# A change to a kernel

A Trainium2 kernel in raw Bass. Each change is traced through the code before it is run; then its result is given, and at the end why.

## The inputs

From the reference program:

~~~python
kernel_name = 'mk_gnn_ffn_d4_gnn_r32_f22b5f'
~~~

The reference program's inputs, by name, type and shape:

~~~text
x: float32 [3125, 256]
src: int32 [50000]
dst: int32 [50000]
edge_attr_5: float32 [50000, 5]
edge_weight: float32 [50000]
node_type_19: int32 [3125]
L0_gnn_W_qkv: float32 [256, 768]
L0_gnn_b_qkv: float32 [768]
L0_gnn_W_out: float32 [512, 256]
L0_gnn_b_out: float32 [256]
L0_ffn_Wr: float32 [256, 8]
L0_ffn_br: float32 [8]
L0_ffn_W1: float32 [8, 256, 256]
L0_ffn_b1: float32 [8, 256]
L0_ffn_g1: float32 [8, 256]
L0_ffn_be1: float32 [8, 256]
L0_ffn_m1: float32 [8, 256]
L0_ffn_v1: float32 [8, 256]
L0_ffn_W2: float32 [8, 256, 256]
L0_ffn_b2: float32 [8, 256]
L0_ffn_g2: float32 [8, 256]
L0_ffn_be2: float32 [8, 256]
L0_ffn_m2: float32 [8, 256]
L0_ffn_v2: float32 [8, 256]
L0_ffn_Wo: float32 [8, 256, 256]
L0_ffn_bo: float32 [8, 256]
L1_gnn_W1l: float32 [512, 256]
L1_gnn_b1: float32 [512]
L1_gnn_W1r: float32 [512, 256]
L1_gnn_W2l: float32 [256, 512]
L1_gnn_b2: float32 [256]
L1_gnn_W2r: float32 [256, 512]
L1_ffn_attention_mask: float32 [8, 1, 1, 128]
L1_ffn_wr: float32 [256, 1]
L1_ffn_br: float32 [1]
L1_ffn_w1: float32 [256, 1024]
L1_ffn_b1: float32 [1024]
L1_ffn_w2: float32 [1024, 256]
L1_ffn_b2: float32 [256]
L2_gnn_Wk: float32 [19, 256, 192]
L2_gnn_bk: float32 [19, 192]
L2_gnn_Wq: float32 [19, 256, 192]
L2_gnn_bq: float32 [19, 192]
L2_gnn_Wv: float32 [19, 256, 192]
L2_gnn_bv: float32 [19, 192]
L2_gnn_Wa: float32 [19, 512, 256]
L2_gnn_ba: float32 [19, 256]
L2_gnn_gamma: float32 [19, 256]
L2_gnn_beta: float32 [19, 256]
L2_gnn_w_time: float32 [32]
L2_gnn_b_time: float32 [32]
L2_ffn_sW1: float32 [256, 256]
L2_ffn_sb1: float32 [256]
L2_ffn_sW2: float32 [256, 128]
L2_ffn_sb2: float32 [128]
L2_ffn_sW3: float32 [128, 256]
L2_ffn_sb3: float32 [256]
L2_ffn_eW1: float32 [4, 256, 128]
L2_ffn_eb1: float32 [4, 128]
L2_ffn_eW2: float32 [4, 128, 64]
L2_ffn_eb2: float32 [4, 64]
L2_ffn_eW3: float32 [4, 64, 256]
L2_ffn_eb3: float32 [4, 256]
L2_ffn_gW: float32 [256, 4]
L2_ffn_gb: float32 [4]
L3_gnn_weight: float32 [256, 256]
L3_ffn_weight: float32 [256, 256]
L3_ffn_bias: float32 [256]
~~~

## The kernel

This version passes the check below. Parts that the changes do not touch are left out, as marked.

~~~python
import numpy as np
from contextlib import ExitStack
import concourse.bass as bass
from concourse import mybir
F32 = mybir.dt.float32
I32 = mybir.dt.int32
U32 = mybir.dt.uint32
BF16 = mybir.dt.bfloat16
ALU = mybir.AluOpType
ACT = mybir.ActivationFunctionType
AXX = mybir.AxisListType.X
P = 128
N = 3125
NT = -(-N // P)
NP = NT * P
D = 256
GT = 5
NG = NT // GT
GR = GT * P
HR = GR // 2
E = 50000
CH = 8
# ... lines 23 to 30 stand in the diff
LO, OTHER, TB, TA, TC, WGT, KEY = range(7)
BIG = 1.0e30
LN_EPS = 1e-5
BN_EPS = 1e-3
def ds(start, size):
    return bass.ds(start, size)
class Phase:
    def __init__(self, nc, name):
        self.nc, self.name, self.stack, self.numbers = nc, name, ExitStack(), []
    def __enter__(self):
        return self
    def __exit__(self, *a):
        self.stack.__exit__(*a)
# ... lines 44 to 51 left out
    def sem(self, name):
        s = self.stack.enter_context(self.nc.semaphore(f"{self.name}_{name}"))
# ... lines 54 to 59 left out
    def sb(self, name, shape, dt=F32):
        return self.stack.enter_context(self.nc.sbuf_tensor(f"{self.name}_{name}", shape, dt))
    def ps(self, name, shape, dt=F32):
        return self.stack.enter_context(self.nc.psum_tensor(f"{self.name}_{name}", shape, dt))
    def block(self):
        return self.stack.enter_context(self.nc.Block())
def make_constants(nc, c):
    with Phase(nc, "const") as ph:
        made, cut, i_int = ph.sem("made"), ph.sem("cut"), ph.sem("i_int")
        row_i = ph.sb("row_i", [P, ST], I32)
# ... lines 70 to 72 left out
        def _(pool):
            nc.gpsimd.memset(c["ident"][:], 0.0).then_inc(made, 1)
            nc.gpsimd.memset(c["ones"][:], 1.0).then_inc(made, 1)
            nc.gpsimd.iota(row_i[:], [[1, ST]], base=0, channel_multiplier=0).then_inc(i_int, 1)
# ... lines 77 to 92 left out
def sort_edges(nc, c, io, slots, degree, starts):
    keys = ("dst", "src")
    with Phase(nc, "sort") as ph:
        loaded, filled, blank_made = ph.sem("loaded"), ph.sem("filled"), ph.sem("blank")
        split, floated, zeroed = ph.sem("split"), ph.sem("floated"), ph.sem("zeroed")
        hot = ph.sems("hot", 2)
        counted = ph.sems("counted", 2)
        total, t1, t2, ended = ph.sem("total"), ph.sem("t1"), ph.sem("t2"), ph.sem("ended")
# ... lines 101 to 110 left out
        blank = ph.sb("blank", [P, ST, PW])
# ... lines 112 to 115 left out
        small = ph.sb("small", [NT, 2, 8])
        small_i = ph.sb("small_i", [NT, 2, 2], I32)
        incl = ph.sb("incl", [NT, 2, P])
        past = ph.sb("past", [NT, ST])
        i25 = c["iota"][:, 0:NT]
        i128 = c["iota"][:, 0:P]
        with ph.nc.psum_tensor("sort_hist", [NT, 2, 512], F32) as hist, \
                ph.nc.psum_tensor("sort_misc", [P, 2, 512], F32) as misc, ph.nc.Block() as block:
            @block.sync
            def _(sp):
# ... lines 126 to 130 left out
                for k in range(2):
                    sp.dma_start(slots[k].rearrange("(p t) w -> p t w", t=ST), blank[:]).then_inc(filled, 16)
# ... lines 133 to 152 left out
            def _(dve):
                dve.wait_ge(loaded, 64)
                for k in range(2):
                    nc.vector.tensor_scalar(hi_i[k][:], key_i[k][:], 7, None, ALU.logical_shift_right)
# ... lines 157 to 165 left out
                with nc.vector.Fori(0, NCH) as it:
                    for k in range(2):
# ... lines 168 to 171 left out
                        nc.vector.tensor_tensor(
                            hot_lo[k][:], i128.unsqueeze(1).to_broadcast([P, CH, P]),
                            lo[k][:, ds(it * CH, CH)].unsqueeze(2).to_broadcast([P, CH, P]),
                            ALU.is_equal).then_inc(hot[k], 1)
                dve.wait_ge(total, 1)
                for k in range(2):
                    nc.vector.tensor_copy(count[k][:, 1, :], hist[:, k, 0:P]).then_inc(t1, 1)
                dve.wait_ge(t1, 2)
                for k in range(2):
                    nc.vector.tensor_reduce(small[:, k, 0:1], count[k][:, 1, :], AXX, ALU.add)
# ... lines 182 to 203 stand in the diff
                dve.wait_ge(t1, 11)
                for k in range(2):
                    nc.vector.tensor_scalar(starts[k][:], incl[:, k, :], small[:, k, 5:6], None,
                                            ALU.add)
                for k in range(2):
                    if k:
                        dve.wait_ge(total, 3)
                    nc.vector.tensor_scalar(past[:], c["iota"][0:NT, :], small[:, k, 4:5], None,
                                            ALU.is_ge).then_inc(ended, 1)
                    dve.wait_ge(total, 3 + k)
                    nc.vector.tensor_scalar(c["block_f"][k][:], misc[:, k, 0:ST], float(NT - 1), None,
                                            ALU.min).then_inc(t1, 1)
                    dve.wait_ge(t1, 12 + k)
                    nc.vector.tensor_copy(c["block_i"][k][:], c["block_f"][k][:])
                nc.vector.tensor_copy(degree[:], misc[:, 0, 500 - NT:500])
            @block.tensor
            def _(pe):
# ... lines 221 to 223 left out
                with nc.tensor.Fori(0, NCH) as it:
                    for k in range(2):
                        pe.wait_ge(hot[k], it + 1)
# ... lines 227 to 234 left out
                nc.tensor.matmul(misc[0:NT, 0, 0:2], c["before_row"][0:NT, 0:NT], small[:, :, 2],
                                 start=True, stop=True).then_inc(total, 1)
                pe.wait_ge(t1, 8)
                nc.tensor.transpose(misc[:, 0, 500 - NT:500], count[0][:, 1, :], c["ident"][0:NT, 0:NT])
                for k in range(2):
                    pe.wait_ge(ended, k + 1)
                    nc.tensor.matmul(misc[:, k, 0:ST], c["ones"][0:NT, :], past[:],
                                     start=True, stop=True).then_inc(total, 1)
        row = [ph.sb(f"row{k}", [P, CH * P], I32) for k in range(2)]
# ... lines 244 to 265 left out
        hist8 = ph.ps("hist8", [NT, CH * P])
        look = ph.ps("look", [P, CH * P])
        turn = ph.ps("turn", [NT, CH * P], BF16)
        block = ph.block()
        @block.sync
        def _(sp):
            with nc.sync.Fori(0, NCH) as it:
                for k in range(2):
                    sp.wait_ge(ranked[k], it)
                    sp.dma_start(row[k][:], io[keys[k] + "_r"][ds(it * (CH * P), CH * P)]
                                 .partition_broadcast(P)).then_inc(row_in[k], 16)
        @block.vector
        def _(dve):
# ... lines 279 to 281 left out
            with nc.vector.Fori(0, NCH) as it:
                for k in range(2):
# ... lines 284 to 293 left out
                    for j in range(CH):
                        last = nc.vector.scalar_tensor_tensor(
                            junk[:, j * P:(j + 1) * P], row[k][:, j * P:(j + 1) * P], key[k][:, ds(it * CH + j, 1)],
# ... lines 297 to 318 left out
                    nc.vector.tensor_scalar(pos_i[k][:, :, 2], pos_i[k][:, :, 0], 7, None,
                                            ALU.logical_shift_right).then_inc(s2[k], 1)
# ... lines 321 to 368 left out
        def _(pool):
# ... lines 370 to 379 left out
            for k in range(2):
                pool.wait_ge(scattered[k], NCH * CH * 16)
def turn_slot_rows(nc, c, slots, lo_rows, key_rows):
    TQ = ST // 4
    with Phase(nc, "turn") as ph:
# ... lines 385 to 392 left out
        def _(sp):
            for k in range(2):
                sp.dma_start(slot[k][:], slots[k].rearrange("(p t) w -> p t w", t=ST)).then_inc(loaded, 16)
# ... lines 396 to 446 left out
class Group:
    def __init__(self, ph, c, src, name="g", pT=None, scale=None, ahead=None):
# ... lines 449 to 454 left out
    def normalise(self, dve, it):
        dve.wait_ge(self.turned, it)
        for j in range(GT):
            i = it * GT + j
            row = self.src[:, ds(i, 1), 0:D].rearrange("p a b -> p (a b)")
# ... lines 460 to 486 left out
def rowof(t, i):
    return t[:, ds(i, 1), :].rearrange("p a b -> p (a b)")
def attention_inputs(nc, c, io, X, q_rows, kv_table):
    with Phase(nc, "qkv") as ph:
# ... lines 491 to 510 left out
        def _(dve):
            dve.wait_ge(loaded, 32)
            with nc.vector.Fori(0, NG) as it:
                g.normalise(dve, it)
                for j in range(GT):
# ... lines 516 to 521 left out
                    nc.vector.tensor_tensor(rowof(X, i), rowof(X, i), bias[:, 0:D], ALU.add).then_inc(moved, 1)
# ... lines 523 to 546 left out
def attention_scores(nc, c, slots, lo_rows, q_rows, kv_table, v_stream, scores, blocks):
    H, DH = 8, D // 8
    with Phase(nc, "score") as ph:
        slot = ph.sb("slot", [P, ST + 2 * U, PW])
        lo_row = ph.sb("lo_row", [P, 2, U * P])
        hotT = ph.sb("hotT", [P, 2, U, P])
# ... lines 553 to 555 left out
        q = [ph.ps(f"q{u}", [P, U, D]) for u in range(2)]
        loaded, started = ph.sem("loaded"), ph.sem("started")
        row_in, picked, hot = ph.sems("row_in", 2), ph.sems("picked", 2), ph.sems("hot", 2)
        gathered, asked, mult = ph.gather_sems(2), ph.sems("asked", 2), ph.sems("mult", 2)
# ... lines 560 to 563 left out
        def _(sp):
            sp.dma_start(slot[:, 0:ST, :], slots.rearrange("(p t) w -> p t w", t=ST)).then_inc(loaded, 16)
            with nc.sync.Fori(0, NU // 2) as it:
                for u in range(2):
                    sp.wait_ge(hot[u], it)
# ... lines 569 to 589 left out
        def _(dve):
            dve.wait_ge(loaded, 16)
            nc.vector.memset(slot[:, ST:, :], 0.0).then_inc(started, 1)
# ... lines 593 to 598 left out
            with nc.vector.Fori(0, NU // 2) as it:
                for u in range(2):
                    dve.wait_ge(row_in[u], it * 16 + 16)
                    dve.wait_ge(asked[u], it)
                    nc.vector.tensor_scalar(hotT[:, u, :, :].rearrange("p a b -> p (a b)"), lo_row[:, u, :],
                                            c["iota_p"][:], None, ALU.is_equal).then_inc(hot[u], 1)
# ... lines 605 to 616 left out
        @block.tensor
        def _(pe):
            with nc.tensor.Fori(0, NU // 2) as it:
                for u in range(2):
                    nb = load_blocks(nc.tensor, blocks, it * 2 + u)
# ... lines 622 to 639 stand in the diff
        key = ph.sb("key", [P, L])
        neg = ph.sb("neg", [P, L + 1])
        top = ph.sb("top", [P, L])
        tin = ph.sb("tin", [P, S, P])
        j_sel, h_sel = ph.sb("j_sel", [P, J]), ph.sb("h_sel", [P, P])
# ... lines 645 to 651 left out
        pt = [ph.ps(f"pt{s}", [P, P]) for s in range(S)]
        pall = ph.ps("pall", [P, 4 * J])
# ... lines 654 to 665 left out
        def _(dve):
# ... lines 667 to 677 left out
            nc.vector.tensor_scalar(ints[:, 1, P + 1:P + 2], ints[:, 0, P:P + 1], H.bit_length() - 1, None,
                                    ALU.logical_shift_right).then_inc(step, 1)
# ... lines 680 to 760 left out
def attention_values(nc, c, name, slots, v_stream, ex, blocks, agg, H, VW):
    W = D + H
    with Phase(nc, name) as ph:
        slot = ph.sb("slot", [P, ST, PW])
# ... lines 765 to 771 stand in the diff
        block = ph.block()
        @block.sync
        def _(sp):
            sp.dma_start(slot[:], slots.rearrange("(p t) w -> p t w", t=ST)).then_inc(loaded, 16)
# ... lines 776 to 781 left out
        def _(act):
            with nc.scalar.Fori(0, NU // 2) as it:
                for u in range(2):
                    act.wait_ge(summed[u], it)
                    last = nc.scalar.copy(
                        msg[:, u, :, VW:VW + H],
                        ex[:, ds((it * 2 + u) * (U * H), U * H)].rearrange("p (j h) -> p j h", h=H))
                    if VW < D:
                        act.wait_ge(v_in[u], it * 16 + 16)
                        last = nc.scalar.copy(msg[:, u, :, VW + H:W], v[:, u, :, VW:D])
                    last.then_inc(tailed[u], 1)
        @block.vector
        def _(dve):
            def make(it, u):
                dve.wait_ge(summed[u], it)
                nc.vector.tensor_tensor(
                    hot[:, u, :, :], c["iota"][:, 0:P].unsqueeze(1).to_broadcast([P, U, P]),
# ... lines 799 to 801 left out
                nc.vector.tensor_tensor(
                    msg[:, u, :, 0:VW].rearrange("p j (h d) -> p j h d", h=H),
                    v[:, u, :, 0:VW].rearrange("p j (h d) -> p j h d", h=H),
                    ex[:, ds((it * 2 + u) * (U * H), U * H)].rearrange("p (j h) -> p j h", h=H)
                    .unsqueeze(3).to_broadcast([P, U, H, VW // H]), ALU.mult).then_inc(scaled[u], 1)
# ... lines 807 to 820 stand in the diff
            for u in range(2):
                make(0, u)
            with nc.vector.Fori(0, NU // 2 - 1) as it:
                for u in range(2):
# ... lines 825 to 828 left out
        @block.tensor
        def _(pe):
            with nc.tensor.Fori(0, NU // 2) as it:
                for u in range(2):
# ... lines 833 to 842 stand in the diff
    with Phase(nc, "attn_out") as ph:
        w = ph.sb("w", [P, 2, D])
        msg = ph.sb("msg", [P, GT, D])
        den = ph.sb("den", [P, NT, H])
        rec = ph.sb("rec", [P, NT, H])
        mT = ph.sb("mT", [P, GT, 2, P])
        pT = ph.ps("pT", [P, GT, 512])
        prod = ph.ps("prod", [P, 3, 512])
        loaded, clipped, recd, made = ph.sem("loaded"), ph.sem("clipped"), ph.sem("recd"), ph.sem("made")
        turned, copied, done, added = ph.sem("turned"), ph.sem("copied"), ph.sem("done"), ph.sem("added")
# ... lines 853 to 857 left out
        def _(dve):
            nc.vector.tensor_scalar(den[:], agg[:, :, D:D + H], 1e-20, None, ALU.max).then_inc(clipped, 1)
# ... lines 860 to 862 left out
            with nc.vector.Fori(0, NG) as it:
                dve.wait_ge(turned, it * GT)
                for j in range(GT):
                    i = it * GT + j
                    nc.vector.tensor_tensor(
                        msg[:, j, :].rearrange("p (h d) -> p h d", h=H),
                        agg[:, ds(i, 1), 0:D].rearrange("p a (h d) -> p (a h) d", h=H),
                        rec[:, ds(i, 1), :].rearrange("p a h -> p (a h)").unsqueeze(2)
                        .to_broadcast([P, H, D // H]), ALU.mult).then_inc(made, 1)
                for j in range(GT):
                    i = it * GT + j
                    dve.wait_ge(done, i + 1)
                    nc.vector.tensor_tensor(rowof(X, i), rowof(X, i), prod[:, j % 3, 0:D],
                                            ALU.add).then_inc(added, 1)
        @block.tensor
        def _(pe):
            pe.wait_ge(loaded, 16)
            with nc.tensor.Fori(0, NG) as it:
                for j in range(GT):
                    pe.wait_ge(made, it * GT + j + 1)
                    pe.wait_ge(copied, it * GT + j)
                    for h in range(2):
                        last = nc.tensor.transpose(pT[:, j, h * P:(h + 1) * P], msg[:, j, h * P:(h + 1) * P],
                                                   c["ident"][:])
                    last.then_inc(turned, 1)
                for j in range(GT):
                    pe.wait_ge(copied, it * GT + j + 1)
                    pe.wait_ge(added, it * GT + max(j - 2, 0))
# ... lines 891 to 901 left out
class Products:
    def __init__(self, ph, jobs, g):
        self.nc, self.jobs = ph.nc, jobs
        self.hp = ph.ps("hp", [P, 4, 512])
        self.yp = [ph.ps("yp", [P, 512])[:, 0:D], g.pT[:, 2, 0:D]]
# ... lines 907 to 910 left out
    def multiply(self, pe, it, before=None):
# ... lines 912 to 955 left out
    def __init__(self, ph, c, g, experts, w, bias_row, extra=0):
# ... lines 957 to 991 left out
        base = it * steps
# ... lines 993 to 1034 left out
def expert_layers(nc, c, io, X):
    NE, M = 8, 2
    with Phase(nc, "moe0") as outer:
        s1, t1, s2, t2 = (outer.sb(k, [P, NE * M]) for k in ("s1", "t1", "s2", "t2"))
        batch_norm_terms(nc, c, "bn1", io, ["F0b1", "F0g1", "F0be1", "F0m1", "F0v1"], s1, t1)
        batch_norm_terms(nc, c, "bn2", io, ["F0b2", "F0g2", "F0be2", "F0m2", "F0v2"], s2, t2)
        with Phase(nc, "moe0_") as ph:
# ... lines 1042 to 1052 left out
            def take_bias(j):
                return lambda it, y: nc.vector.tensor_tensor(rowof(X, it * GT + j), rowof(X, it * GT + j), y, ALU.add)
            def take_expert(j, e):
                def take(it, y):
                    nc.vector.wait_ge(pr.taken, it * (GT * (NE + 1)) + GT * e + j + 1)
                    return nc.vector.scalar_tensor_tensor(
                        rowof(X, it * GT + j), y, gate.wt[:, j, e:e + 1], rowof(X, it * GT + j), ALU.mult, ALU.add)
# ... lines 1060 to 1063 left out
            for what, e in order:
# ... lines 1065 to 1069 left out
                w, x, h, s, b = (w1, g.xT, h1, s1, t1) if what == "first" else (w2, h1, h2, s2, t2)
# ... lines 1071 to 1116 left out
                    pe.sem_inc(g.used, 1)
def aggregate(nc, c, name, slots, table, blocks, agg, weighted):
    R = 4
    with Phase(nc, name) as ph:
        slot = ph.sb("slot", [P, ST + R * U, PW])
# ... lines 1122 to 1128 stand in the diff
        block = ph.block()
        @block.sync
        def _(sp):
            sp.dma_start(slot[:, 0:ST, :], slots.rearrange("(p t) w -> p t w", t=ST)).then_inc(loaded, 16)
        @block.scalar
# ... lines 1134 to 1146 left out
        def _(pool):
            with nc.gpsimd.Fori(0, NU // R) as it:
                for u in range(R):
# ... lines 1150 to 1152 left out
                    for j in range(U):
                        pool.indirect_dma_start(
                            out=row[:, u, j, :], out_offset=None, in_=table,
# ... lines 1156 to 1158 left out
        def _(dve):
            def make(n, u):
                dve.wait_ge(summed[u], n)
                for j in range(U):
                    t = (n * R + u) * U + j
                    last = nc.vector.tensor_scalar(
                        hot[:, u, j, :], c["iota"][:, 0:P], slot[:, ds(t, 1), LO],
                        slot[:, ds(t, 1), WGT] if weighted else None, ALU.is_equal,
                        ALU.mult if weighted else ALU.bypass)
                last.then_inc(made[u], 1)
# ... lines 1169 to 1179 stand in the diff
            dve.wait_ge(cleared, 2)
            make(0, 0)
            with nc.vector.Fori(0, NU // R - 1) as it:
                for u in range(R):
# ... lines 1184 to 1188 left out
                add(NU // R - 1, u)
        @block.tensor
        def _(pe):
            with nc.tensor.Fori(0, NU // R) as it:
# ... lines 1193 to 1202 stand in the diff
        xn = ph.sb("xn", [P, GT, D])
        normed, stored = ph.sem("normed"), ph.sems("stored", GT)
        block = ph.block()
        @block.vector
        def _(dve):
            with nc.vector.Fori(0, NG) as it:
                for j in range(GT):
                    i = it * GT + j
                    dve.wait_ge(stored[j], it * 16)
                    nc.vector.tensor_scalar(xn[:, j, :], rowof(X, i), c["mean"][:, ds(i, 1)],
# ... lines 1213 to 1222 left out
def sage_layers(nc, c, io, X, agg, degree, inv_deg, z_table):
    M = 4
    with Phase(nc, "sage") as ph:
        g = Group(ph, c, X)
        m = Group(ph, c, agg, "m", pT=g.pT, scale=inv_deg, ahead=g)
# ... lines 1228 to 1242 left out
        def take_x(j):
            def take(it, y):
                nc.vector.wait_ge(biased, it * GT + j + 1)
                return nc.vector.tensor_tensor(rowof(X, it * GT + j), rowof(X, it * GT + j), y, ALU.add)
# ... lines 1247 to 1266 left out
        def _(dve):
            dve.wait_ge(loaded, 64)
            nc.vector.tensor_scalar(inv_deg[:], degree[:], 1.0, None, ALU.max).then_inc(clipped, 1)
# ... lines 1270 to 1272 left out
            with nc.vector.Fori(0, NG) as it:
# ... lines 1274 to 1276 left out
                for j in range(GT):
                    nc.vector.tensor_tensor(rowof(X, it * GT + j), rowof(X, it * GT + j), b2[:], ALU.add
# ... lines 1279 to 1298 left out
def add_scaled(nc, name, X, agg, scale):
    with Phase(nc, name) as ph:
        block = ph.block()
        @block.vector
        def _(dve):
            with nc.vector.Fori(0, NT) as i:
                nc.vector.scalar_tensor_tensor(rowof(X, i), agg[:, ds(i, 1), 0:D].rearrange("p a b -> p (a b)"),
                                               scale[:, ds(i, 1)], rowof(X, i), ALU.mult, ALU.add)
def choose_tokens(nc, c, io, X, row_dram, chosen):
    TOP = int(0.5 * N) - 1
    LAST = N - (NT - 1) * P
    with Phase(nc, "choose") as ph:
# ... lines 1311 to 1317 left out
        part = ph.sb("part", [P, NT, 4])
# ... lines 1319 to 1333 left out
        def _(dve):
# ... lines 1335 to 1366 left out
            nc.vector.tensor_reduce(rank[:], part[:], AXX, ALU.add).then_inc(step, 1)
# ... lines 1368 to 1377 left out
def chosen_ffn(nc, c, io, X, chosen):
    M = 8
# ... lines 1380 to 1430 left out
def mixture_ffn(nc, c, io, X):
    NE, K = 4, 2
# ... lines 1433 to 1561 left out
def row_product(nc, c, io, name, X, weight, take_to_dram=None, bias=None):
# ... lines 1563 to 1615 left out
def add_relu(nc, name, X, agg):
    with Phase(nc, name) as ph:
        block = ph.block()
        @block.vector
        def _(dve):
            with nc.vector.Fori(0, NT) as i:
                nc.vector.scalar_tensor_tensor(rowof(X, i), agg[:, ds(i, 1), 0:D].rearrange("p a b -> p (a b)"),
                                               0.0, rowof(X, i), ALU.max, ALU.add)
TY = 19
TT = 45
TG = TT // GT
PROJ, TD, H2 = 192, 32, 4
DK = (PROJ + TD) // H2
# ... lines 1629 to 1632 left out
def sort_nodes(nc, c, io, X, pos_i, type_i, xs):
    with Phase(nc, "nodes") as ph:
        ty_i, ty = ph.sb("ty_i", [P, NT], I32), ph.sb("ty", [P, NT])
        hot, incl, tmp = ph.sb("hot", [P, TY, NT]), ph.sb("incl", [P, TY, NT]), ph.sb("tmp", [P, TY, NT])
# ... lines 1637 to 1656 left out
        def _(dve):
# ... lines 1658 to 1680 left out
            V.tensor_scalar(num_i[:, 1, :], num_i[:, 0, :], 7, None, ALU.logical_shift_right).then_inc(step, 1)
# ... lines 1682 to 1695 left out
            V.tensor_scalar(tt[:], tt[:], float(TY - 1), None, ALU.min).then_inc(step, 1)
            dve.wait_ge(step, 12)
            V.tensor_copy(type_i[:], tt[:])
            V.tensor_tensor(tmp[:], tmp[:], hot[:], ALU.mult).then_inc(step, 1)
# ... lines 1700 to 1725 left out
def type_projections(nc, c, io, type_i, xs, kvq_s):
    with Phase(nc, "typed") as ph:
# ... lines 1728 to 1734 left out
        with Phase(nc, "typed_q") as pq:
# ... lines 1736 to 1747 left out
            def _(dve):
                dve.wait_ge(qloaded, 96)
                for n, (dst, q) in enumerate(((w[:, :, 2 * PROJ:], wq[:]), (wb[:, :, 2 * PROJ:], bq[:]))):
                    nc.vector.tensor_tensor(dst, q[:, :, 0:DK], q[:, :, DK:2 * DK], ALU.add).then_inc(summed, 1)
                    dve.wait_ge(summed, 3 * n + 1)
                    nc.vector.tensor_tensor(dst, dst, q[:, :, 2 * DK:3 * DK], ALU.add).then_inc(summed, 1)
                    dve.wait_ge(summed, 3 * n + 2)
                    nc.vector.tensor_tensor(dst[:, :, 0:PROJ - 3 * DK], dst[:, :, 0:PROJ - 3 * DK],
                                            q[:, :, 3 * DK:], ALU.add).then_inc(summed, 1)
# ... lines 1757 to 1809 left out
def nodes_back(nc, c, pos_i, kvq_s, vk_table, q_rows):
    with Phase(nc, "back") as ph:
# ... lines 1812 to 1827 left out
        def _(dve):
            for i in range(NT):
                dve.wait_ge(got[i % GT], 16 * (i // GT) + 16)
                nc.vector.tensor_copy(q_rows[:, i, :], y[:, i % GT, 2 * PROJ:]).then_inc(kept, 1)
# ... lines 1832 to 1838 left out
def timed_scores(nc, c, io, name, slots, lo_rows, q_rows, vk_table, v_stream, scores, blocks):
    W = PROJ + TD
    with Phase(nc, name) as ph:
# ... lines 1842 to 1845 left out
        hotT = ph.sb("hotT", [P, 2, U, P])
# ... lines 1847 to 1854 left out
        row_in, picked, hot = ph.sems("row_in", 2), ph.sems("picked", 2), ph.sems("hot", 2)
        gathered, asked, mult = ph.gather_sems(2), ph.sems("asked", 2), ph.sems("mult", 2)
# ... lines 1857 to 1861 left out
        def _(sp):
            sp.dma_start(slot[:, 0:ST, :], slots.rearrange("(p t) w -> p t w", t=ST)).then_inc(loaded, 16)
            sp.dma_start(wt[:], io["T2w"].partition_broadcast(P)).then_inc(loaded, 16)
            sp.dma_start(bt[:], io["T2b"].partition_broadcast(P)).then_inc(loaded, 16)
            with nc.sync.Fori(0, NU // 2) as it:
                for u in range(2):
                    sp.wait_ge(hot[u], it)
# ... lines 1869 to 1893 left out
        def _(act):
            act.wait_ge(loaded, 48)
            nc.scalar.activation(logt[:], slot[:, 0:ST, TB:TB + 3], ACT.Ln, bias=c["ones"][:, 0:1]
# ... lines 1897 to 1909 left out
        def _(dve):
            V = nc.vector
            V.memset(slot[:, ST:, :], 0.0).then_inc(prepared, 1)
# ... lines 1913 to 1919 left out
            with nc.vector.Fori(0, NU // 2) as it:
                for u in range(2):
                    dve.wait_ge(row_in[u], it * 16 + 16)
                    dve.wait_ge(asked[u], it)
                    V.tensor_scalar(hotT[:, u, :, :].rearrange("p a b -> p (a b)"), lo_row[:, u, :],
                                    c["iota_p"][:], None, ALU.is_equal).then_inc(hot[u], 1)
# ... lines 1926 to 1943 left out
                for u in range(2):
                    dve.wait_ge(asked[u], it + 1)
                    dve.wait_ge(mult[u], it)
                    V.tensor_copy(qs[:, u, :, 0:DK - TD], q[u][:, :, 0:DK - TD])
                    dve.wait_ge(waved[u], it + 1)
                    V.tensor_tensor(qs[:, u, :, DK - TD:], q[u][:, :, DK - TD:DK], emb[:, u, :, 2, :], ALU.add
# ... lines 1950 to 1954 left out
                    V.tensor_tensor(
                        prod[:, u, :, :].rearrange("p j (h d) -> p j h d", d=DK),
                        vk[:, u, :, PROJ:].rearrange("p j (h d) -> p j h d", d=DK),
                        qs[:, u, :, :].unsqueeze(2).to_broadcast([P, U, H2, DK]), ALU.mult).then_inc(mult[u], 1)
                for u in range(2):
                    dve.wait_ge(mult[u], it + 1)
                    V.tensor_reduce(scores[:, ds((it * 2 + u) * (U * H2), U * H2)],
                                    prod[:, u, :, :].rearrange("p j (h d) -> p (j h) d", d=DK), AXX, ALU.add
                                    ).then_inc(summed[u], 1)
        @block.tensor
        def _(pe):
            with nc.tensor.Fori(0, NU // 2) as it:
                for u in range(2):
                    nb = load_blocks(nc.tensor, blocks, it * 2 + u)
# ... lines 1969 to 1975 stand in the diff
    VW = PROJ + TD
    with Phase(nc, name) as ph:
        den, rec = ph.sb("den", [P, NT, H2]), ph.sb("rec", [P, NT, H2])
        t = ph.sb("t", [P, NT, VW])
# ... lines 1980 to 1982 left out
        def _(dve):
            V = nc.vector
            V.tensor_scalar(den[:], agg[:, :, VW:VW + H2], 1e-16, None, ALU.add).then_inc(s, 1)
# ... lines 1986 to 1989 left out
            for h in range(H2):
                cols = slice(h * DK, (h + 1) * DK)
                last = V.tensor_tensor(dst[:, :, cols], agg[:, :, cols],
                                       rec[:, :, h:h + 1].to_broadcast([P, NT, DK]), ALU.mult)
            if first:
                V.tensor_copy(both[:, :, VW:D], agg[:, :, VW + H2:D + H2])
            else:
# ... lines 1997 to 1999 left out
                V.tensor_tensor(both[:, :, VW:D], both[:, :, VW:D], agg[:, :, VW + H2:D + H2], ALU.add)
def type_output(nc, c, io, pos_i, type_i, both, xs, as_, X):
    with Phase(nc, "tout") as ph:
# ... lines 2003 to 2005 left out
        pT, prod = ph.ps("pT", [P, 3, 512]), ph.ps("prod", [P, GT, 512])
# ... lines 2007 to 2009 left out
        added, counted, aggred, rooted, recd = (ph.sem(k) for k in ("added", "counted", "aggred", "rooted", "recd"))
# ... lines 2011 to 2056 left out
        with ph.nc.Block() as block:
            @block.sync
            def _(sp):
                with nc.sync.Fori(0, TG) as it:
                    sp.wait_ge(turned, it)
                    sp.dma_start(a[:], as_.rearrange(order, p=P)[:, ds(it * GT, GT), :]).then_inc(a_in, 16)
                    sp.wait_ge(added, it * GT)
# ... lines 2064 to 2068 left out
            def _(pe):
                with nc.tensor.Fori(0, TG) as it:
# ... lines 2071 to 2079 left out
                    pe.wait_ge(added, it * GT)
# ... lines 2081 to 2102 left out
            def _(dve):
                V = nc.vector
                with nc.vector.Fori(0, TG) as it:
                    dve.wait_ge(x_in, it * 16 + 16)
                    dve.wait_ge(stored, it * 16)
                    for j in range(GT):
                        dve.wait_ge(done, it * GT + j + 1)
                        V.tensor_tensor(y[:, j, :], prod[:, j, 0:D], x[:, j, :], ALU.add).then_inc(added, 1)
                    for j in range(GT):
                        dve.wait_ge(added, it * GT + j + 1)
# ... lines 2113 to 2124 left out
                    for j in range(GT):
                        t = nc.vector.value_load(type_i[0:1, ds(it * GT + j, 1)], min_val=0, max_val=TY - 1)
# ... lines 2127 to 2169 left out
def gnn_ffn_kernel(nc, io, out):
    def table(name, *shape):
        return nc.dram_tensor(name, shape, F32, kind="Internal").ap()
    with ExitStack() as whole:
        def sb(name, shape, dt=F32, stack=whole):
            return stack.enter_context(nc.sbuf_tensor(name, shape, dt))
        c = dict(ident=sb("ident", [P, P]), ones=sb("ones", [P, P]), before_col=sb("before_col", [P, P]),
                 before_row=sb("before_row", [P, P]), iota=sb("iota", [P, ST]), iota_p=sb("iota_p", [P, 1]),
                 eps=sb("eps", [P, 1]), ident_h=sb("ident_h", [P, P], BF16),
# ... lines 2179 to 2185 stand in the diff
        key_rows = [table(f"key_rows{k}", P * ST) for k in range(2)]
        v_stream = table("v_stream", P, ST, D)
        node_table = table("node_table", NP, D)
        make_constants(nc, c)
        load_nodes(nc, io["x"], X)
        with ExitStack() as part:
            starts = [sb(f"starts{k}", [NT, P], stack=part) for k in range(2)]
            sort_edges(nc, c, io, slots, degree, starts)
# ... lines 2194 to 2199 stand in the diff
            attention_scores(nc, c, slots[0], lo_rows[0], Q, kv_table, v_stream, scores, c["block_i"][0])
            segment_softmax(nc, c, "soft0", 8, 32 ** -0.5, key_rows[0], scores)
            attention_values(nc, c, "values0", slots[0], v_stream, scores, c["block_i"][0], agg, 8, D)
            attention_output(nc, c, io, X, agg)
        layernorm_stats(nc, c, "norm1", X)
# ... lines 2205 to 2215 stand in the diff
        layernorm_stats(nc, c, "norm4", X)
        with ExitStack() as part:
            pos_i, type_i = sb("pos_i", [P, NT], I32, part), sb("type_i", [P, TT], I32, part)
            sorted_x, sorted_agg = table("sorted_x", TT * P, D), table("sorted_agg", TT * P, D)
            sorted_kvq, vk_table = table("sorted_kvq", TT * P, KVQ), table("vk_table", NP, 2 * PROJ)
            sort_nodes(nc, c, io, X, pos_i, type_i, sorted_x)
# ... lines 2222 to 2228 stand in the diff
                    timed_scores(nc, c, io, f"timed{k}", slots[k], lo_rows[k], q_rows, vk_table, v_stream,
                                 scores, c["block_i"][k])
                    segment_softmax(nc, c, f"soft2{k}", H2, DK ** -0.5, key_rows[k], scores)
                    attention_values(nc, c, f"values2{k}", slots[k], v_stream, scores, c["block_i"][k], agg,
                                     H2, PROJ + TD)
                    fold_direction(nc, f"fold{k}", agg, both, k == 0)
            type_output(nc, c, io, pos_i, type_i, both, sorted_x, sorted_agg, X)
        layernorm_stats(nc, c, "norm5", X)
# ... lines 2237 to 2244 stand in the diff
def laid_out(i):
    def cols(a):
        return a.reshape(-1, P).T
    def pad(a, rows, value):
# ... lines 2249 to 2285 left out
    arrays, io = {}, {}
# ... lines 2287 to 2289 left out
        io[name] = nc.dram_tensor(f"in_{name}_dram", a.shape, _mybir.dt.from_np(a.dtype), kind="ExternalInput").ap()
# ... lines 2291 to 2294 left out
~~~

## The check

Each version is built for the chip and then run in the instruction-level simulator with its race detector on. The run must end, and the outputs must be finite and agree with the reference within bounds. A version can fail by a data race, a semaphore race, a deadlock, NaN or inf, wrong values, a read of memory that it has not written, or a refusal by the build. The simulator fills memory that was never written with NaN and refuses most reads of bytes that still belong to an earlier tile.

## Change 1, to the kernel above

~~~diff
--- before.py
+++ after.py
@@ -23,8 +23,9 @@
 NCH = -(-E // (P * CH))
 ET = NCH * CH
 EP = ET * P
-ST = 416
-assert NCH * CH * P + NT * (P - 1) < (ST + 1) * P
+RUN = 2
+ST = 448
+assert NCH * CH * P + NT * (RUN * P - 1) <= ST * P
 U = 4
 NU = ST // U
 PW = 8
@@ -182,22 +183,23 @@
                     nc.vector.tensor_tensor_scan(incl[:, k, :], c["ones"][0:NT, :], count[k][:, 1, :], 0.0,
                                                  ALU.mult, ALU.add).then_inc(t1, 1)
                 dve.wait_ge(t1, 4)
-                nc.vector.tensor_scalar(small[:, :, 1:2], small[:, :, 0:1], float(P - 1), None,
+                nc.vector.tensor_scalar(small[:, :, 1:2], small[:, :, 0:1], float(RUN * P - 1), None,
                                         ALU.add).then_inc(t1, 1)
                 dve.wait_ge(t1, 5)
                 nc.vector.tensor_copy(small_i[:, :, 0:1], small[:, :, 1:2]).then_inc(t1, 1)
                 dve.wait_ge(t1, 6)
-                nc.vector.tensor_scalar(small_i[:, :, 1:2], small_i[:, :, 0:1], 7, None,
-                                        ALU.logical_shift_right).then_inc(t1, 1)
+                nc.vector.tensor_scalar(small_i[:, :, 1:2], small_i[:, :, 0:1],
+                                        (RUN * P).bit_length() - 1, None, ALU.logical_shift_right).then_inc(t1, 1)
                 dve.wait_ge(t1, 7)
                 nc.vector.tensor_copy(small[:, :, 2:3], small_i[:, :, 1:2]).then_inc(t2, 1)
                 dve.wait_ge(total, 2)
                 nc.vector.tensor_copy(small[:, :, 3], misc[0:NT, 0, 0:2]).then_inc(t1, 1)
                 dve.wait_ge(t1, 8)
-                nc.vector.tensor_tensor(small[:, :, 4:5], small[:, :, 3:4], small[:, :, 2:3], ALU.add)
-                nc.vector.tensor_scalar(small[:, :, 5:6], small[:, :, 3:4], float(P), None,
+                nc.vector.tensor_tensor(small[:, :, 6:7], small[:, :, 3:4], small[:, :, 2:3], ALU.add)
+                nc.vector.tensor_scalar(small[:, :, 5:6], small[:, :, 3:4], float(RUN * P), None,
                                         ALU.mult).then_inc(t1, 1)
                 dve.wait_ge(t1, 9)
+                nc.vector.tensor_scalar(small[:, :, 4:5], small[:, :, 6:7], float(RUN), None, ALU.mult)
                 for k in range(2):
                     nc.vector.tensor_tensor(incl[:, k, :], incl[:, k, :], count[k][:, 1, :],
                                             ALU.subtract).then_inc(t1, 1)
@@ -622,18 +624,19 @@
                     pe.wait_ge(hot[u], it + 1)
                     pe.wait_ge(mult[u], it)
                     for j in range(U):
-                        last = nc.tensor.matmul(q[u][:, j, :], hotT[:, u, j, :], rowof(q_rows, nb[j]),
+                        last = nc.tensor.matmul(q[u][:, j, :], hotT[:, u, j, :], rowof(q_rows, nb[j // RUN]),
                                                 start=True, stop=True)
                     last.then_inc(asked[u], 1)
 def slot_next(slot, it, u):
     return slot[:, ds((it * 2 + 2 + u) * U, U), OTHER].bitcast(I32)
 def load_blocks(eng, blocks, unit):
-    return [eng.value_load(blocks[0:1, ds(unit * U + j, 1)], min_val=0, max_val=NT - 1) for j in range(U)]
+    return [eng.value_load(blocks[0:1, ds(unit * U + j, 1)], min_val=0, max_val=NT - 1)
+            for j in range(0, U, RUN)]
 def segment_softmax(nc, c, name, H, scale, key_rows, scores):
     J = P // H
     G = ST // J
     L = G * P
-    R = 13
+    R = ST // (P // 4)
     S = G // R
     with Phase(nc, name) as ph:
         sc = ph.sb("sc", [P, L])
@@ -765,7 +768,7 @@
         hot = ph.sb("hot", [P, 2, U, P])
         v = ph.sb("v", [P, 2, U, D])
         msg = ph.sb("msg", [P, 2, U, W])
-        out = [ph.ps(f"out{u}", [P, U, 512]) for u in range(2)]
+        out = [ph.ps(f"out{u}", [P, U // RUN, 512]) for u in range(2)]
         loaded = ph.sem("loaded")
         v_in, made, scaled, tailed = ph.sems("v_in", 2), ph.sems("made", 2), ph.sems("scaled", 2), ph.sems("tailed", 2)
         summed, added, cleared = ph.sems("summed", 2), ph.sems("added", 2), ph.sem("cleared")
@@ -807,14 +810,14 @@
             def add(it, u):
                 nb = load_blocks(nc.vector, blocks, it * 2 + u)
                 dve.wait_ge(summed[u], it + 1)
-                for j in range(U):
-                    if j:
-                        dve.wait_ge(added[u], it * U + j)
+                for r in range(U // RUN):
+                    if r:
+                        dve.wait_ge(added[u], it * (U // RUN) + r)
                     else:
-                        dve.wait_ge(added[1 - u], (it + u) * U)
-                    nc.vector.tensor_tensor(agg[:, ds(nb[j], 1), 0:W].rearrange("p a b -> p (a b)"),
-                                            agg[:, ds(nb[j], 1), 0:W].rearrange("p a b -> p (a b)"),
-                                            out[u][:, j, 0:W], ALU.add).then_inc(added[u], 1)
+                        dve.wait_ge(added[1 - u], (it + u) * (U // RUN))
+                    nc.vector.tensor_tensor(agg[:, ds(nb[r], 1), 0:W].rearrange("p a b -> p (a b)"),
+                                            agg[:, ds(nb[r], 1), 0:W].rearrange("p a b -> p (a b)"),
+                                            out[u][:, r, 0:W], ALU.add).then_inc(added[u], 1)
             nc.vector.memset(agg[:], 0.0).then_inc(cleared, 1)
             dve.wait_ge(loaded, 16)
             dve.wait_ge(cleared, 1)
@@ -833,10 +836,10 @@
                     pe.wait_ge(made[u], it + 1)
                     pe.wait_ge(scaled[u], it + 1)
                     pe.wait_ge(tailed[u], it + 1)
-                    pe.wait_ge(added[u], it * U)
+                    pe.wait_ge(added[u], it * (U // RUN))
                     for j in range(U):
-                        last = nc.tensor.matmul(out[u][:, j, 0:W], hot[:, u, j, :], msg[:, u, j, :],
-                                                start=True, stop=True)
+                        last = nc.tensor.matmul(out[u][:, j // RUN, 0:W], hot[:, u, j, :], msg[:, u, j, :],
+                                                start=(j % RUN == 0), stop=(j % RUN == RUN - 1))
                     last.then_inc(summed[u], 1)
 def attention_output(nc, c, io, X, agg):
     H = 8
@@ -1122,7 +1125,7 @@
         hot = ph.sb("hot", [P, R, U, P])
         idx = ph.sb("idx", [P, R, U], I32)
         row = ph.sb("row", [P, R, U, D])
-        out = [ph.ps(f"out{u}", [P, U, 512]) for u in range(2)]
+        out = [ph.ps(f"out{u}", [P, U // RUN, 512]) for u in range(2)]
         loaded, cleared, released = ph.sem("loaded"), ph.sem("cleared"), ph.sem("released")
         picked, gathered = ph.sems("picked", R), ph.gather_sems(R)
         made, summed, added = ph.sems("made", R), ph.sems("summed", R), ph.sem("added")
@@ -1169,11 +1172,11 @@
             def add(n, u):
                 nb = load_blocks(nc.vector, blocks, n * R + u)
                 dve.wait_ge(summed[u], n + 1)
-                for j in range(U):
-                    dve.wait_ge(added, (n * R + u) * U + j)
-                    nc.vector.tensor_tensor(agg[:, ds(nb[j], 1), 0:D].rearrange("p a b -> p (a b)"),
-                                            agg[:, ds(nb[j], 1), 0:D].rearrange("p a b -> p (a b)"),
-                                            out[u % 2][:, j, 0:D], ALU.add).then_inc(added, 1)
+                for r in range(U // RUN):
+                    dve.wait_ge(added, (n * R + u) * (U // RUN) + r)
+                    nc.vector.tensor_tensor(agg[:, ds(nb[r], 1), 0:D].rearrange("p a b -> p (a b)"),
+                                            agg[:, ds(nb[r], 1), 0:D].rearrange("p a b -> p (a b)"),
+                                            out[u % 2][:, r, 0:D], ALU.add).then_inc(added, 1)
             nc.vector.memset(agg[:], 0.0).then_inc(cleared, 1)
             nc.vector.memset(slot[:, ST:, :], 0.0).then_inc(cleared, 1)
             dve.wait_ge(loaded, 16)
@@ -1193,10 +1196,10 @@
                 for u in range(R):
                     pe.wait_ge(made[u], it + 1)
                     pe.wait_ge(gathered[u], (it + 1) * (16 * U))
-                    pe.wait_ge(added, it * (R * U) + max(u - 1, 0) * U)
+                    pe.wait_ge(added, (it * R + max(u - 1, 0)) * (U // RUN))
                     for j in range(U):
-                        last = nc.tensor.matmul(out[u % 2][:, j, 0:D], hot[:, u, j, :], row[:, u, j, :],
-                                                start=True, stop=True)
+                        last = nc.tensor.matmul(out[u % 2][:, j // RUN, 0:D], hot[:, u, j, :], row[:, u, j, :],
+                                                start=(j % RUN == 0), stop=(j % RUN == RUN - 1))
                     last.then_inc(summed[u], 1)
 def store_normalised(nc, c, name, X, table):
     with Phase(nc, name) as ph:
@@ -1969,7 +1972,7 @@
                     pe.wait_ge(hot[u], it + 1)
                     pe.wait_ge(qadd[u], it)
                     for j in range(U):
-                        last = nc.tensor.matmul(q[u][:, j, 0:DK], hotT[:, u, j, :], rowof(q_rows, nb[j]),
+                        last = nc.tensor.matmul(q[u][:, j, 0:DK], hotT[:, u, j, :], rowof(q_rows, nb[j // RUN]),
                                                 start=True, stop=True)
                     last.then_inc(asked[u], 1)
 def fold_direction(nc, name, agg, both, first):
@@ -2179,7 +2182,7 @@
                  mean=sb("mean", [P, NT]), rstd=sb("rstd", [P, NT]),
                  block_f=[sb(f"block_f{k}", [P, ST]) for k in range(2)],
                  block_i=[sb(f"block_i{k}", [P, ST], I32) for k in range(2)])
-        X, agg = sb("X", [P, NT, D]), sb("agg", [P, NT, 264])
+        X = sb("X", [P, NT, D])
         degree, inv_degree, chosen = sb("degree", [P, NT]), sb("inv_degree", [P, NT]), sb("chosen", [P, NT])
         slots = [table(f"slots{k}", P * ST, PW) for k in range(2)]
         lo_rows = [table(f"lo_rows{k}", P * ST) for k in range(2)]
@@ -2194,6 +2197,7 @@
         turn_slot_rows(nc, c, slots, lo_rows, key_rows)
         layernorm_stats(nc, c, "norm0", X)
         with ExitStack() as part:
+            agg = sb("agg0", [P, NT, D + 8], stack=part)
             Q, scores = sb("Q", [P, NT, D], stack=part), sb("scores0", [P, ST * 8], stack=part)
             kv_table = table("kv_table", NP, 2 * D)
             attention_inputs(nc, c, io, X, Q, kv_table)
@@ -2205,11 +2209,13 @@
         expert_layers(nc, c, io, X)
         layernorm_stats(nc, c, "norm2", X)
         store_normalised(nc, c, "xn", X, node_table)
-        aggregate(nc, c, "mean1", slots[0], node_table, c["block_i"][0], agg, False)
         sage_table = table("sage_table", NP, D)
-        sage_layers(nc, c, io, X, agg, degree, inv_degree, sage_table)
-        aggregate(nc, c, "mean2", slots[0], sage_table, c["block_i"][0], agg, False)
-        add_scaled(nc, "add_mean2", X, agg, inv_degree)
+        with ExitStack() as part:
+            agg = sb("agg1", [P, NT, D], stack=part)
+            aggregate(nc, c, "mean1", slots[0], node_table, c["block_i"][0], agg, False)
+            sage_layers(nc, c, io, X, agg, degree, inv_degree, sage_table)
+            aggregate(nc, c, "mean2", slots[0], sage_table, c["block_i"][0], agg, False)
+            add_scaled(nc, "add_mean2", X, agg, inv_degree)
         layernorm_stats(nc, c, "norm3", X)
         choose_tokens(nc, c, io, X, table("router_row", NP), chosen)
         chosen_ffn(nc, c, io, X, chosen)
@@ -2222,7 +2228,7 @@
             type_projections(nc, c, io, type_i, sorted_x, sorted_kvq)
             both = sb("both", [P, NT, D], stack=part)
             with ExitStack() as inner:
-                q_rows = sb("q_rows", [P, NT, DK], stack=inner)
+                agg, q_rows = sb("agg2", [P, NT, D + H2], stack=inner), sb("q_rows", [P, NT, DK], stack=inner)
                 scores = sb("scores2", [P, ST * H2], stack=inner)
                 nodes_back(nc, c, pos_i, sorted_kvq, vk_table, q_rows)
                 for k in range(2):
@@ -2237,8 +2243,10 @@
         mixture_ffn(nc, c, io, X)
         layernorm_stats(nc, c, "norm6", X)
         row_product(nc, c, io, "support", X, "G3w", take_to_dram=node_table)
-        aggregate(nc, c, "weighted", slots[1], node_table, c["block_i"][1], agg, True)
-        add_relu(nc, "relu3", X, agg)
+        with ExitStack() as part:
+            agg = sb("agg3", [P, NT, D], stack=part)
+            aggregate(nc, c, "weighted", slots[1], node_table, c["block_i"][1], agg, True)
+            add_relu(nc, "relu3", X, agg)
         layernorm_stats(nc, c, "norm7", X)
         row_product(nc, c, io, "last", X, "F3w", bias="F3b")
         store_nodes(nc, X, out)
~~~

### Trace

1. The diff, hunk by hunk.
- Constants: `RUN = 2`, `ST` 416 to 448, new assert.
- Sort: round-up constant, shift, scale, column 6 of `small`, and a new unsignalled write of column 4.
- `attention_scores`, `timed_scores`: `nb[j // RUN]`. `load_blocks` returns two values.
- `segment_softmax`: `R = ST // (P // 4)`.
- `attention_values`, `aggregate`: `out` has `U // RUN` banks, pairs of matmuls accumulate, and the `added` counts are halved.
- Top level: `agg` becomes `agg0` [P,25,264], `agg1` [P,25,256], `agg2` [P,25,260], `agg3` [P,25,256], each in a scope.

2. Capacity. `NCH` = ceil(50000/1024) = 49, so 49·1024 = 50176. With NT = 25, padding is at most 25·255 = 6375. The sum 56551 is at most 448·128 = 57344, so the assert holds. `NU` = 112, `NU // 2` = 56, `NU // 4` = 28, all exact.

3. Sort arithmetic. A count n gives (n+255)>>8 runs, since `(RUN * P).bit_length() - 1` = 9-1 = 8. Column 3 is the number of runs before the block, column 5 is 256 times that, and column 4 is 2·(before + own). `past` tests tile t against column 4, which is even, so tiles 2i and 2i+1 always count the same ended blocks. Tiles after all the runs count 25 and `ALU.min` makes that 24, inside `max_val=NT - 1`. Values stay below 57344, exact in fp32.

4. Are the new column writes ordered? The `t1` total runs: two copies 2, scans 4, round-up 5, copy 6, shift 7, copy of column 3 to 8, multiply 9, two subtractions 11. None of these counts moved. Column 6 is written with no increment, directly before the column 5 multiply that raises `t1` to 9. The wait for 9 precedes `small[:, :, 6:7]` being read. VectorE is a strict FIFO in the Trainium skill's TensorE page, and a later instruction's completion stands for the earlier one.

5. Column 4 is now written after that wait, again without an increment. Could `past` read it stale? The VectorE page of the Trainium skill warns that a same-engine read after a write needs a semaphore or an intervening op. Here two subtractions follow, both signalled, then `dve.wait_ge(t1, 11)`, then the `starts` writes, then `past`. The second subtraction's increment comes behind the column 4 write in the FIFO, so the read is held behind it. Column 6 is inside `small`'s eight columns and is written before it is read. Closed.

6. PSUM in the sort. `misc[:, k, 0:ST]` now covers columns 0..447, and the degree transpose sits at 475..499 of bank 0. Is there overlap? 448 is below 475. The later `start=True` matmul clears bits over the bank, not data, so `degree` still reads its values. 448 fp32 also fit a 512-column bank.

7. Block loads. `range(0, U, RUN)` loads columns unit·4 and unit·4+2. `nb[j // RUN]` for j = 0,1,2,3 gives 0,0,1,1. By step 3 tile unit·4+1 shares the block of unit·4. A tile of padding alone has the same block; wholly blank tiles already existed at the stream's end.

8. Accumulation. `out[u]` is [P,2,512] fp32, so each r is one whole 2 KiB bank. j=0 starts and j=1 stops in bank 0; j=2 and 3 do so in bank 1. No other group opens between the two matmuls of a pair in that bank, so the zero region of one start cannot erase another open group. Widths are 264, 260 and 256, within 512. Two `out` tensors take four banks instead of eight. `last` is the j=3 matmul, and matmuls complete in program order, so `summed` covers both banks.

9. `attention_values` counts. Each unit adds 2 to `added[u]`.
- it=0, u=0, r=0 waits `added[1]` for 0; r=1 waits `added[0]` for 1.
- u=1, r=0 waits `added[0]` for 2; r=1 waits `added[1]` for 1.
- it=1, u=0, r=0 waits `added[1]` for 2; the middle trip it=28 waits for 56.
- The last, it=55, u=1, waits `added[0]` for 112, which is what 56 trips give.
Every read-add-write of `agg` therefore waits for the previous one, including two runs of the same node block. TensorE waits `added[u]` for 2·it before overwriting `out[u]`, exactly the earlier trips' reads.

10. `aggregate` counts. The r-th add waits for (4n+u)·2 + r: 0,1 for the first unit, 2,3 for the second, and 222,223 for the last at n=27, u=3. TensorE at it=0 waits 0,0,2,4 for u=0..3. Unit u=2 reuses `out[0]` and needs unit 0's two adds: 2. Unit u=3 reuses `out[1]` and needs units 0 and 1: 4. At it=1, u=0 it waits for 8, all of trip 0. These are the old waits divided by two, so neither an early overwrite nor a new cycle appears.

11. Softmax shapes. H=8: J=16, G=28, L=3584, R=14, S=2, and R·S = 28 = G. H=4: J=32, G=14, L=1792, R=14, S=1, and R·S = 14 = G. The formula fits both calls. The loop bodies are left out.

12. Other uses of ST. `TQ` = 112, at most 128 partitions. The `slot` tails ST+8 and ST+16 are symbolic. The scatter's index arithmetic is left out, but the printed shift by 7 turns position into tile and does not depend on RUN.

13. `agg` scopes. Who reads columns past 255? `attention_output` reads `D:D + H` = 256..263 of `agg0`, which has 264. In the timed part W = 256+4 = 260, and `fold_direction` reads up to `D + H2` = 260 of `agg2`. `aggregate`, `sage_layers`, `add_scaled` and `add_relu` use 0:D. Each new `agg` is filled by `nc.vector.memset(agg[:], 0.0)` before its first add: `attention_values` waits `cleared` for 1, `aggregate` for 2. No printed call after a scope closes takes `agg`; `type_output` takes `both`.

14. Can reuse of freed `agg` bytes race? Each phase's instructions sit inside an `nc.Block()` that ends before the scope does. `add_scaled` leaves its X writes unsignalled for the next phase, so the block boundary already had to order its last vector accesses.

15. Space. Standing tensors come to about 37.4 KB. The attention part adds 26400 + 25600 + 14336, making about 103.7 KB. Softmax prints `sc`, `key`, `neg`, `top` at about 14336 each plus about 1.6 KB, giving about 162.7 KB against 212,992 or so. Lines 645 to 651 are left out, so the total cannot be formed; the growth is roughly 1 KiB per L-long tensor. Sort, expert and mixture phases lose `agg` and gain about 25 KB.

16. Weighing. No printed line gives a fault. The riskiest new access is the unsignalled column 4 write read by `past`, closed by `dve.wait_ge(t1, 11)`. The remaining risks are the hidden tensors of the softmax phase and hidden code depending on ST. The forecast is a pass.

Verdict before the run: it passes the check (chance of passing: 87 in 100).

### Result

The version passed the check.

## Why change 1 passed

A near version was refused by the build:

~~~text
AssertionError: ran out of SBUF while allocating tensor tout_x_back (dt.float32[128, 5, 256]); need 5120B, have 4940B (base=224404, top=229344)
  line 2295, in kernel: gnn_ffn_kernel(nc, io, out)
  line 2238, in gnn_ffn_kernel: type_output(nc, c, io, pos_i, type_i, both, sorted_x, sorted_agg, X)
  line 2138, in type_output: back = px.sb("back", [P, GT, D])
  line 62, in sb: return self.stack.enter_context(self.nc.sbuf_tensor(f"{self.name}_{name}", shape, dt))
~~~

From that version to this one (the hunks that bear on the fault; 3 others are left out):

~~~diff
--- before.py
+++ after.py
@@ -2183,5 +2183,5 @@
                  block_f=[sb(f"block_f{k}", [P, ST]) for k in range(2)],
                  block_i=[sb(f"block_i{k}", [P, ST], I32) for k in range(2)])
-        X, agg = sb("X", [P, NT, D]), sb("agg", [P, NT, 264])
+        X = sb("X", [P, NT, D])
         degree, inv_degree, chosen = sb("degree", [P, NT]), sb("inv_degree", [P, NT]), sb("chosen", [P, NT])
         slots = [table(f"slots{k}", P * ST, PW) for k in range(2)]
@@ -2226,5 +2229,5 @@
             both = sb("both", [P, NT, D], stack=part)
             with ExitStack() as inner:
-                q_rows = sb("q_rows", [P, NT, DK], stack=inner)
+                agg, q_rows = sb("agg2", [P, NT, D + H2], stack=inner), sb("q_rows", [P, NT, DK], stack=inner)
                 scores = sb("scores2", [P, ST * H2], stack=inner)
                 nodes_back(nc, c, pos_i, sorted_kvq, vk_table, q_rows)
~~~

The tightest place was SBUF space. `ST` goes from 416 to 448, which lengthens every tensor sized by it, while a kernel-long `agg` of 25·264·4 = 26400 bytes per partition would stay live through phases that never use it.

The near version kept `X, agg = sb("X", [P, NT, D]), sb("agg", [P, NT, 264])`. The build stopped in `type_output` at `tout_x_back`: 5·256·4 = 5120 bytes needed, 229344 − 224404 = 4940 left, so 180 bytes short. `type_output` takes `both` and no `agg`.

In this version `agg2` is entered on `inner`, which closes before `type_output`, so neither its 25·260·4 = 26000 bytes nor the 26400 of a kernel-long `agg` are held there. The deciding rule, that an allocation must fit below the top, comes from the message; that a tensor is freed when its context exits comes from the code's stacks.

The scoped tensors still fit their readers: `attention_output` reads `D:D + H`, up to 264 of `agg0`; `fold_direction` reads up to `D + H2` = 260 of `agg2`; `attention_values` uses `0:W`, the same 264 and 260; the others use `0:D`. Each is cleared by `nc.vector.memset(agg[:], 0.0)` before its first add.

The paired accumulation holds too: each pair has its own bank, opened by `start=(j % RUN == 0)`, and every `added` count is scaled by `U // RUN`.

On a chip. No chip run of this version is shown, and a pass in the simulator leaves that open.

The trace in hindsight. The forecast was right. Steps 5, 8, 9, 10 and 13 decided it: the column order, one bank per pair, the halved counts and the scoped `agg` widths.

Step 15 says of the limit "against 212,992"; the message's top is 229344, but the message does not print where allocation starts, so it does not by itself give the usable size. It added up the softmax phase, where space did not run out in the near version, and did not look at `type_output`, where dropping `agg` is what makes the build fit. Steps 11, 12 and 15 leaned on left-out lines, and step 14 inferred the block boundary's ordering from the code it had to protect. The build settles the space doubt named in step 16, and the pass settles, in the simulator, the hidden uses of `ST` named there.

To carry over. When a change enlarges a constant that sizes many buffers, check the SBUF peak of every later phase, including those that do not use the kernel-long tensors. When such a tensor is split into scoped ones, check each one's width against its widest reader and its first write.
